# Expert accumulation moved from a GpSimd add to an accumulating DMA issued from the GpSimd queue, with the `acc_added` counts rescaled

A Trainium2 kernel in raw Bass, reviewed for correctness before it was run.

## The reference

~~~python
import numpy as np
import jax
import jax.numpy as jnp
def _softmax(x, axis=-1):
    return jax.nn.softmax(x, axis=axis)
def _gelu(x):
    return jax.nn.gelu(x, approximate=True)
def _silu(x):
    return jax.nn.silu(x)
def _sigmoid(x):
    return jax.nn.sigmoid(x)
def _layernorm(x, axis=-1, eps=1e-05):
    m = jnp.mean(x, axis=axis, keepdims=True)
    v = jnp.var(x, axis=axis, keepdims=True)
    return (x - m) / jnp.sqrt(v + eps)
def _scatter_add(tgt, idx, src, axis=0):
    return tgt.at[idx].add(src)
def _segment_sum(src, seg, n):
    return jax.ops.segment_sum(src, seg, n)
kernel_name = 'mk_recurrent_d1_jaxref_r8_d6ab42'
def setup_inputs(seed: int=0):
    np.random.seed(seed)
    _w = jnp.asarray
    def _L0_attn_setup():
        import jax, jax.numpy as jnp
        import numpy as np
        B, L, D, DIN, S, R, K = (2, 128, 128, 256, 16, 64, 4)
        key = jax.random.key(seed)
        ks = jax.random.split(key, 8)
        f = lambda k, sh, sc: jax.random.normal(k, sh, jnp.float32) * sc
        return {'x': f(ks[0], (B, L, D), 1.0), 'norm_w': jnp.ones((D,), jnp.float32), 'W_in': f(ks[1], (D, 2 * DIN), D ** (-0.5)), 'conv_w': f(ks[2], (DIN, 1, K), 0.5), 'conv_b': jnp.zeros((DIN,), jnp.float32), 'W_x': f(ks[3], (DIN, R + 2 * S), DIN ** (-0.5)), 'W_dt': f(ks[4], (R, DIN), R ** (-0.5)), 'b_dt': f(ks[5], (DIN,), 0.1), 'A_log': jnp.log(jnp.broadcast_to(jnp.arange(1, S + 1, dtype=jnp.float32), (DIN, S))), 'D_skip': jnp.ones((DIN,), jnp.float32), 'W_out': f(ks[6], (DIN, D), DIN ** (-0.5))}
    _L0_attn_in = _L0_attn_setup()
    def _L0_ffn_setup():
        import jax, jax.numpy as jnp
        import numpy as np
        E = 8
        D = 128
        H = 256
        TOP_K = 2
        key = jax.random.key(seed)
        k_x, k_g, k_w1, k_w2 = jax.random.split(key, 4)
        B, S = (4, 256)
        inp = {'input': jax.random.normal(k_x, (B, S, D), dtype=jnp.float32), 'Wg': jax.random.normal(k_g, (D, E), dtype=jnp.float32) * 0.02, 'W1': jax.random.normal(k_w1, (E, D, H), dtype=jnp.float32) * 0.02, 'b1': jnp.zeros((E, H), dtype=jnp.float32), 'W2': jax.random.normal(k_w2, (E, H, D), dtype=jnp.float32) * 0.02, 'b2': jnp.zeros((E, D), dtype=jnp.float32)}
        return inp
    _L0_ffn_in = _L0_ffn_setup()
    _d = {'L0_attn_x': _L0_attn_in['x'], 'L0_attn_norm_w': _L0_attn_in['norm_w'], 'L0_attn_W_in': _L0_attn_in['W_in'], 'L0_attn_conv_w': _L0_attn_in['conv_w'], 'L0_attn_conv_b': _L0_attn_in['conv_b'], 'L0_attn_W_x': _L0_attn_in['W_x'], 'L0_attn_W_dt': _L0_attn_in['W_dt'], 'L0_attn_b_dt': _L0_attn_in['b_dt'], 'L0_attn_A_log': _L0_attn_in['A_log'], 'L0_attn_D_skip': _L0_attn_in['D_skip'], 'L0_attn_W_out': _L0_attn_in['W_out'], 'L0_ffn_Wg': _L0_ffn_in['Wg'], 'L0_ffn_W1': _L0_ffn_in['W1'], 'L0_ffn_b1': _L0_ffn_in['b1'], 'L0_ffn_W2': _L0_ffn_in['W2'], 'L0_ffn_b2': _L0_ffn_in['b2']}
    _x0 = _d['L0_attn_x']
    _d['L0_attn_x'] = jax.random.normal(jax.random.fold_in(jax.random.key(seed), 1), (8, 256, 128), dtype=_x0.dtype)
    del _x0
    return _d
def reference(L0_attn_x, L0_attn_norm_w, L0_attn_W_in, L0_attn_conv_w, L0_attn_conv_b, L0_attn_W_x, L0_attn_W_dt, L0_attn_b_dt, L0_attn_A_log, L0_attn_D_skip, L0_attn_W_out, L0_ffn_Wg, L0_ffn_W1, L0_ffn_b1, L0_ffn_W2, L0_ffn_b2):
    def _L0_attn_ref(x, norm_w, W_in, conv_w, conv_b, W_x, W_dt, b_dt, A_log, D_skip, W_out):
        import jax, jax.numpy as jnp
        import numpy as np
        B, L, D, DIN, S, R, K = (2, 128, 128, 256, 16, 64, 4)
        eps = 1e-05
        xn = x * jax.lax.rsqrt(jnp.mean(x * x, axis=-1, keepdims=True) + eps) * norm_w
        xz = xn @ W_in
        xi, z = jnp.split(xz, 2, axis=-1)
        xt = jnp.transpose(xi, (0, 2, 1))
        xc = jax.lax.conv_general_dilated(xt, conv_w, (1,), [(K - 1, 0)], feature_group_count=DIN)
        xc = jnp.transpose(xc, (0, 2, 1)) + conv_b
        xc = jax.nn.silu(xc)
        xd = xc @ W_x
        dt, Bm, Cm = jnp.split(xd, [R, R + S], axis=-1)
        dt = jax.nn.softplus(dt @ W_dt + b_dt)
        A = -jnp.exp(A_log)
        dA = jnp.exp(dt[..., None] * A)
        dBu = (dt * xc)[..., None] * Bm[:, :, None, :]
        def comb(c1, c2):
            a1, b1 = c1
            a2, b2 = c2
            return (a1 * a2, a2 * b1 + b2)
        _, h = jax.lax.associative_scan(comb, (dA, dBu), axis=1)
        y = jnp.einsum('blds,bls->bld', h, Cm) + D_skip * xc
        y = y * jax.nn.silu(z)
        return x + y @ W_out
    def _L0_ffn_ref(input, Wg, W1, b1, W2, b2):
        import jax, jax.numpy as jnp
        import numpy as np
        E = 8
        D = 128
        H = 256
        TOP_K = 2
        logits = jnp.einsum('bsd,de->bse', input, Wg)
        probs = jax.nn.softmax(logits, axis=-1)
        top_vals, top_idx = jax.lax.top_k(probs, TOP_K)
        top_vals = top_vals / jnp.sum(top_vals, axis=-1, keepdims=True)
        onehot = jax.nn.one_hot(top_idx, E, dtype=input.dtype)
        mask = jnp.sum(onehot, axis=2)
        scores = jnp.sum(onehot * top_vals[..., None], axis=2)
        xm = input[None] * jnp.moveaxis(mask, -1, 0)[..., None]
        h = jnp.einsum('ebsd,edh->ebsh', xm, W1) + b1[:, None, None, :]
        h = jax.nn.relu(h)
        y = jnp.einsum('ebsh,ehd->ebsd', h, W2) + b2[:, None, None, :]
        out = jnp.sum(y * jnp.moveaxis(scores, -1, 0)[..., None], axis=0)
        return out
    x = L0_attn_x
    xn = _layernorm(x, axis=-1)
    s = _L0_attn_ref(xn, L0_attn_norm_w, L0_attn_W_in, L0_attn_conv_w, L0_attn_conv_b, L0_attn_W_x, L0_attn_W_dt, L0_attn_b_dt, L0_attn_A_log, L0_attn_D_skip, L0_attn_W_out)
    g = _silu(_L0_ffn_ref(xn, L0_ffn_Wg, L0_ffn_W1, L0_ffn_b1, L0_ffn_W2, L0_ffn_b2))
    x = x + s * g
    return x
_drawn_inputs = setup_inputs
def setup_inputs(seed=0):
    import zlib
    import numpy as np
    out = dict(_drawn_inputs(seed))
    spreads = {'L0_attn_norm_w': (1.0, 0.6),
     'L0_attn_conv_b': (0.0, 0.8),
     'L0_attn_D_skip': (1.0, 0.6),
     'L0_ffn_b1': (0.0, 0.77),
     'L0_ffn_b2': (0.0, 0.1)}
    factors = {'L0_attn_W_dt': 4.717, 'L0_attn_b_dt': 8.0, 'L0_attn_A_log': 8.0}
    for name, (base, spread) in spreads.items():
        noise = np.random.default_rng([zlib.crc32(name.encode()), seed]).standard_normal(out[name].shape)
        drawn = base * np.exp(spread * noise) if base else spread * noise
        out[name] = jnp.asarray(drawn.astype(out[name].dtype))
    for name, factor in factors.items():
        out[name] = (out[name] * factor).astype(out[name].dtype)
    return out
~~~

## The kernel before

This version passed the check below.

Parts that the change does not touch are left out, as marked.

~~~python
from contextlib import ExitStack
import concourse.bass as bass
from concourse import mybir
ALU = mybir.AluOpType
ACT = mybir.ActivationFunctionType
AX = mybir.AxisListType
F32 = mybir.dt.float32
BF16 = mybir.dt.bfloat16
P = 128
BATCH, SEQ, D = 8, 256, 128
DIN, STATES, RANK, TAPS = 256, 16, 64, 4
EXPERTS, HID = 8, 256
TOP = 2
PADS = EXPERTS - TOP
EPS = 1e-5
TOK = BATCH * SEQ
CH = 512
BPC = CH // SEQ
TPC = CH // P
CHUNKS = TOK // CH
TILES = TOK // P
NORM = [range(0, TPC // 2), range(TPC // 2, TPC), range(TPC, TILES)]
DB = DIN // P
GROUP = 4
GD = P // GROUP
QUADS = STATES // GROUP
BLOCKS = DIN // GD
PAIRS = BLOCKS // 2
PER_CHUNK = QUADS * PAIRS
PER_HALF = PER_CHUNK // DB
HALF_PAIRS = PAIRS // DB
UNITS = CHUNKS * PER_CHUNK
HALF = 2 * PER_CHUNK
DEC_RING, HS_RING, HC_RING, YSC_RING = 4, 3, 4, 2
HB = HID // P
PAD = TAPS - 1
FAR = 1.0e28
V_NW, V_CB, V_BDT, V_DS, V_B1, V_END = 0, 1, 3, 5, 7, 23
PRE_JOBS = ["tr", "xc0", "xc1", "dt", "tn", "v0", "v1", "e0", "e1", "B0", "B1"]
FIRST = [(0, 0), (1, 0), (0, 1), (1, 1), (2, 0), (2, 1), (3, 0), (3, 1)]
EARLY = {
    0: ["gl", "m1b", "m0b", "z1"], 1: ["m0a", "z0"], 3: ["m1a"], 9: ["gs"], 10: ["gb"],
}
TABLE = [{
# ... lines 45 to 63 left out
STEPS = [{
# ... lines 65 to 78 left out
START = {
    "second": [0], "gate": [1, 2, 2, 2, 3, 3, 4, 4, 4, 4, 5, 5, 8], "gate_e": [0], "gate_p": [7], "third": [9],
}
AHEAD = [2, 9, 4, 3, 4, 2, 2, 4, 0, 2, 2, 1, 2, 3, 1, 3, 0, 3, 5, 1, 3, 3, 2, 3, 4, 3, 2, 2, 2, 2, 2, 3]
LEAD = 3
LAG = 7
DVE_EXPERTS = [13, 31]
AUX = 3
FIRST_B = 2
FIRST_SUM = 9
BUSY = {"row": 11, "tr": 2, "xc1": 2}
THIRDS, PIECE = 3, CH * STATES // P
OWN = {"o"} | {f"{a}{i}" for a in "e" for i in range(2)} | {f"y{e}" for e in range(EXPERTS)} | {f"m{e}{b}" for e in range(EXPERTS) for b in "ab"}
SLOTS = {n: [(j, 0) for j in EARLY[n]] for n in EARLY}
# ... lines 93 to 98 left out
SLOTS = {n: SLOTS[n] for n in sorted(SLOTS)}
PRE = [("B", int(j[1])) if j[0] == "B" else (j, 0) for j in PRE_JOBS]
JOBS = PRE + [(j, k) for n in SLOTS for j, k in SLOTS[n] if j[-1] != "<"]
STARTED = {(j[:-1], k) for n in SLOTS for j, k in SLOTS[n] if j[-1] == "<"}
# ... lines 103 to 113 left out
END_SLOT = max(max(SLOTS), CHUNKS * HALF + LAG)
GATE_STEPS = 6
GATE_POOL = 2
# ... lines 117 to 121 left out
def mamba_moe(nc, x, norm_w, W_in, conv_w, conv_b, W_x, W_dt, b_dt, A_log, D_skip, W_out,
              Wg, W1, b1, W2, b2, out):
    with ExitStack() as ctx:
        def sb(name, shape, dt=F32):
            return ctx.enter_context(nc.sbuf_tensor(name, shape, dt))
        def sem(name):
            return ctx.enter_context(nc.semaphore(name))
        x_sb = sb("x_sb", [P, CHUNKS, TPC, D])
        xn = sb("xn", [P, CHUNKS, TPC, D])
        acc = sb("acc", [P, 2, CH])
        s_sb = xn[:, :, :, :].rearrange("p c t d -> p c (t d)")
        xnT = sb("xnT", [P, 2, CH])
# ... lines 134 to 191 left out
        hT = sb("hT", [P, 2, HB, CH])
        ysc = sb("ysc", [P, YSC_RING, CH])
        front = ysc[0:V_BDT, 0, 0:P]
        back = ysc[GD:GD + V_END - V_BDT, 0, 0:P]
        csel = ysc[:, YSC_RING - 1, 0:2 * P].rearrange("p (q i d) -> p q i d", q=2, i=GROUP)
        bc_rows = nc.dram_tensor("bc_rows", [CHUNKS, 2 * STATES, CH], F32, kind="Internal").ap()
        def banks(name, n):
            return ctx.enter_context(nc.psum_tensor(name, [P, n, CH], F32))
# ... lines 200 to 210 left out
        ln_mv, ln_ve, ln_rstd, ln_xn = sem("ln_mv"), sem("ln_ve"), sem("ln_rstd"), sem("ln_xn")
        ln_st, off_done = sem("ln_st"), sem("off_done")
        rms_me, rms_r, rms_xr = sem("rms_me"), sem("rms_r"), sem("rms_xr")
        silu_done, sz_done = sem("silu_done"), sem("sz_done")
        conv_step, silu_first = sem("conv_step"), sem("silu_first")
        last_sg_done, base_done, last_done = sem("last_sg_done"), sem("base_done"), sem("last_done")
        acc_added = sem("acc_added")
        b_in, third_step, third_done = sem("b_in"), sem("third_step"), sem("third_done")
        third_set, third_in = sem("third_set"), [sem(f"third_in{i}") for i in range(2)]
        c_out, c_in = sem("c_out"), [sem(f"c_in{i}") for i in range(2)]
        rep_in, rep_soft = [sem(f"rep_in{i}") for i in range(PAIRS)], sem("rep_soft")
        u_done, far_done, e_far, first_done = sem("u_done"), sem("far_done"), sem("e_far"), sem("first_done")
        padded = sem("padded")
        gate_exp, gate_step, gate_pool = sem("gate_exp"), sem("gate_step"), sem("gate_pool")
        filled = sem("filled")
        act_emptied, dve_emptied = sem("act_emptied"), sem("dve_emptied")
        decay_done, dbu_done, scan_done, hc_done = sem("decay_done"), sem("dbu_done"), sem("scan_done"), sem("hc_done")
        hc_last = sem("hc_last")
        tap_done, convolved = sem("tap_done"), sem("convolved")
        reduced = sem("reduced")
        yg_done, yg_half = sem("yg_done"), sem("yg_half")
        half_emptied, half_filled = sem("half_emptied"), sem("half_filled")
        g_done, sg_done, o_done, stored = sem("g_done"), sem("sg_done"), sem("o_done"), sem("stored")
        N_REP = 16 * 2 * GROUP
        N_SETUP, N_SELECTED = 3, QUADS + DB + 1
        N_FRONT, N_ROWS, N_SOFT, N_PROJ, N_MOE = 2, 1, 2, 3, 3 + TPC
        xv_dram = x.rearrange("b (h p) d -> p (b h) d", p=P)
        ov_dram = out.rearrange("b (h p) d -> p (b h) d", p=P)
        order_a = [job for job in JOBS if not by_dve(*job) and (job[0] != "B" or job[1] < FIRST_B)]
        order_v = [job for job in JOBS if by_dve(*job)]
        def bank_of(job, k):
            return px[JOBS.index((job, k)) % AUX]
        def wait_filled(eng, job, k):
            eng.wait_ge(filled, JOBS.index((job, k)) + 1)
        def tap(t):
            return xi[:, t - 1, :] if t < TAPS - 1 else xr[:, :, :].rearrange("p t d -> p (t d)")
        def wait_emptied(eng, job, k):
            if job == "B" and k >= FIRST_B:
                eng.wait_ge(dbu_done, HALF_PAIRS * (k + 1))
            elif by_dve(job, k):
                eng.wait_ge(dve_emptied, order_v.index((job, k)) + 1)
            else:
                eng.wait_ge(act_emptied, order_a.index((job, k)) + 1)
        def wait_silu(eng, kind, k, b):
            if kind == "z":
                eng.wait_ge(sz_done, DB * k + b + 1)
            elif k == 0:
                eng.wait_ge(silu_first, 1) if b == 0 else wait_emptied(eng, "xc1", 0)
            else:
                eng.wait_ge(silu_done, DB * (k - 1) + b + 1)
        def wait_all_emptied(eng, jobs, k):
            wait_emptied(eng, max(jobs, key=lambda job: JOBS.index((job, k))), k)
        pool_experts = [(k, e) for k in range(CHUNKS) for e in range(EXPERTS) if not by_dve(f"y{e}", k)]
        def wait_added(eng, k, e):
            if e < 0:
                wait_emptied(eng, "gb", k)
            elif by_dve(f"y{e}", k):
                wait_emptied(eng, f"y{e}", k)
            else:
                eng.wait_ge(acc_added, pool_experts.index((k, e)) + 1)
        def wait_replicas(eng, k, pair):
            if (k, pair) == (0, 0):
                wait_emptied(eng, "e1", 0)
            elif (k, pair) == (0, 1):
                eng.wait_ge(rep_in[1], N_REP // 2)
                eng.wait_ge(rep_soft, N_REP // 2)
            else:
                eng.wait_ge(rep_in[pair], N_REP * (k + (pair > 1)) + (N_REP // 2 if pair == 1 else 0))
        def decays(n):
            return 2 * n
        def replicas(eng, q, soft=False):
            b, r = divmod(q * GD, P)
            for i in range(GROUP):
                eng.dma_start(rep[GD * i:GD * (i + 1), q], dt_u[r:r + GD, b])\
                    .then_inc(rep_soft if soft else rep_in[q // 2], 16)
        block = ctx.enter_context(nc.Block())
        @block.sync
        def _(sp):
            sp.dma_start(x_sb[:, 0, 0:TPC // 2], xv_dram[:, 0:TPC // 2, :]).then_inc(x_in[0], 16)
            sp.dma_start(front[V_NW:V_NW + 1, :], norm_w.rearrange("(b p) -> b p", p=P)).then_inc(w_front, 16)
            sp.dma_start(win[:, :], W_in[:, :]).then_inc(w_in, 16)
            sp.dma_start(front[V_CB:V_CB + 2, :], conv_b.rearrange("(b p) -> b p", p=P)).then_inc(w_front, 16)
            sp.dma_start(back[V_B1 - V_BDT:, :], b1.rearrange("e (b p) -> (e b) p", p=P)).then_inc(w_rows, 16)
            sp.dma_start(wx[:, :, :], W_x.rearrange("(b p) n -> p b n", p=P)).then_inc(w_proj, 16)
            sp.dma_start(wdt[0:RANK, :], W_dt[:, :]).then_inc(w_proj, 16)
            for i in range(GROUP):
                sp.dma_start(alog[GD * i:GD * (i + 1)].rearrange("p q j s -> p q (j s)"),
                             A_log.rearrange("(q d) s -> d q s", d=GD)).then_inc(w_alog, 16)
            sp.dma_start(x_sb[:, 1:CHUNKS], xv_dram[:, TPC:TILES, :].rearrange("p (c t) d -> p c t d", t=TPC))\
                .then_inc(x_in[2], 16)
            sp.dma_start(wg[:, :], Wg[:, :]).then_inc(w_proj, 16)
            sp.dma_start(w1[:, :, :], W1.rearrange("e d h -> d e h")).then_inc(w_moe, 16)
            sp.dma_start(w2[:, :, :, :], W2.rearrange("e (b p) d -> p e b d", p=P)).then_inc(w_moe, 16)
            sp.dma_start(wout[:, :, :], W_out.rearrange("(b p) n -> p b n", p=P)).then_inc(w_moe, 16)
            sp.wait_ge(consts, 2)
            for i in range(TPC):
                sp.dma_start(b2d[i * EXPERTS:(i + 1) * EXPERTS, i, :], b2[:, :]).then_inc(w_moe, 16)
            def fetch_rows(k):
                wait_emptied(sp, "dt", k)
                sp.dma_start(bc_rows[k], dtp[RANK:RANK + 2 * STATES, :]).then_inc(c_out, 16)
            def repeat_C(k):
                if k > 0:
                    fetch_rows(k)
                sp.wait_ge(c_out, 16 * (k + 1))
                if k >= 2:
                    sp.wait_ge(hc_done, PER_CHUNK * (k - 1))
                for i in range(GROUP):
                    sp.dma_start(Ct[GD * i:GD * (i + 1), k % 2],
                                 bc_rows[k, STATES:].rearrange("(j s) t -> s j t", s=GROUP)[i].partition_broadcast(GD))\
                        .then_inc(c_in[k % 2], 16)
            def repeat_dt_u(k, pair):
                sp.wait_ge(far_done, DB * k + pair // HALF_PAIRS + 1)
                if k > 0:
                    b = pair // HALF_PAIRS
                    free = PER_CHUNK * (k - 1) + PER_HALF * (b + 1) - HALF_PAIRS + pair % HALF_PAIRS + 1
                    sp.wait_ge(decay_done, decays(free))
                    sp.wait_ge(dbu_done, free)
                for q in (2 * pair, 2 * pair + 1):
                    if (k, q) != (0, 3):
# ... lines 330 to 381 left out
        def _(pool):
# ... lines 383 to 393 left out
            def first_roots():
                for g in range(2):
                    t = slice(NORM[g].start, NORM[g].stop)
                    pool.wait_ge(ln_mv, g + 1)
                    pool.tensor_scalar(me[:, t], mv[:, t, 1], 1.0 + EPS, EPS * EPS, ALU.mult, ALU.add).then_inc(rms_me, 1)
                    pool.wait_ge(rms_me, g + 1)
                    pool.wait_ge(consts, 3)
                    pool.tensor_tensor(rr[:, t], me[:, t], mhalf[:, t], ALU.pow).then_inc(rms_r, 1)
                pool.tensor_scalar(ve[:, 0:TPC], mv[:, 0:TPC, 1], 1.0, EPS, ALU.mult, ALU.add).then_inc(ln_ve, 1)
                pool.wait_ge(ln_ve, 1)
                pool.tensor_tensor(rstd[:, 0:TPC], ve[:, 0:TPC], mhalf[:, 0:TPC], ALU.pow).then_inc(ln_rstd, 1)
# ... lines 405 to 408 left out
            def selectors():
# ... lines 410 to 413 left out
                for j in range(QUADS):
                    at = RANK + GROUP * j
                    pool.tensor_copy(sel[:, j], ident[:, at:at + GROUP, None].to_broadcast([P, GROUP, GD]))\
                        .then_inc(selected, 1)
                pool.tensor_tensor(rsel[:, :], ident[:, 0:GD], ident[:, GD:2 * GD], ALU.add).then_inc(rsel_set, 1)
                for i in range(2, GROUP):
                    pool.wait_ge(rsel_set, i - 1)
                    pool.tensor_tensor(rsel[:, :], rsel[:, :], ident[:, GD * i:GD * (i + 1)], ALU.add)\
                        .then_inc(rsel_set if i < GROUP - 1 else selected, 1)
                pool.wait_ge(expA, 1)
# ... lines 424 to 432 left out
            def third_selectors():
                pool.tensor_tensor(tri[:, :], ident[:, 0:STATES], ident[:, STATES:2 * STATES], ALU.add).then_inc(third_set, 1)
                pool.wait_ge(third_set, 1)
                pool.tensor_tensor(tri[:, :], tri[:, :], ident[:, 2 * STATES:3 * STATES], ALU.add).then_inc(third_set, 1)
                pool.wait_ge(third_set, 2)
                for j in range(QUADS):
                    pool.tensor_copy(tsel[:, j], tri[:, GROUP * j:GROUP * (j + 1), None].to_broadcast([P, GROUP, GD]))\
                        .then_inc(third_set, 1)
            def split_B(k):
                pool.wait_ge(b_in, 16 * (k + 1))
                if k > 0:
                    pool.wait_ge(third_in[(k - 1) % 2], 16 * THIRDS * ((k - 1) // 2 + 1))
                pool.tensor_copy(split[:, 0, :], Bt[:, :]).then_inc(third_step, 1)
                pool.wait_ge(third_step, 3 * k + 1)
                pool.tensor_tensor(Bt[:, :], Bt[:, :], split[:, 0, :], ALU.subtract).then_inc(third_step, 1)
                pool.wait_ge(third_step, 3 * k + 2)
                pool.tensor_copy(split[:, 1, :], Bt[:, :]).then_inc(third_step, 1)
                pool.wait_ge(third_step, 3 * k + 3)
                pool.tensor_tensor(split[:, 2, :], Bt[:, :], split[:, 1, :], ALU.subtract).then_inc(third_done, 1)
            def rest_roots():
                g = 2
                t = slice(NORM[g].start, NORM[g].stop)
                pool.wait_ge(ln_mv, 3)
                pool.tensor_scalar(me[:, t], mv[:, t, 1], 1.0 + EPS, EPS * EPS, ALU.mult, ALU.add).then_inc(rms_me, 1)
                pool.tensor_scalar(ve[:, t], mv[:, t, 1], 1.0, EPS, ALU.mult, ALU.add).then_inc(ln_ve, 1)
                pool.wait_ge(rms_me, 4)
                pool.tensor_tensor(rr[:, t], me[:, t], mhalf[:, t], ALU.pow).then_inc(rms_r, 1)
                pool.wait_ge(ln_ve, 2)
                pool.tensor_tensor(rstd[:, t], ve[:, t], mhalf[:, t], ALU.pow).then_inc(ln_rstd, 1)
                pool.wait_ge(rms_r, 3)
                pool.tensor_scalar(me[:, t], mv[:, t, 0], -1.0, None, ALU.mult).then_inc(rms_me, 1)
                pool.wait_ge(rms_me, 5)
                pool.tensor_tensor(off_r[:, t], me[:, t], rr[:, t], ALU.mult).then_inc(off_done, 1)
                pool.wait_ge(ln_rstd, 2)
                pool.tensor_tensor(off_n[:, t], me[:, t], rstd[:, t], ALU.mult).then_inc(off_done, 1)
            def finish(c):
                pool.wait_ge(g_done, c + 1)
                wait_emptied(pool, "o", c)
                pool.tensor_tensor(s_sb[:, c, :], s_sb[:, c, :], acc[:, c % 2, :], ALU.mult).then_inc(sg_done, 1)
                pool.wait_ge(sg_done, c + 1)
                pool.tensor_tensor(s_sb[:, c, :], s_sb[:, c, :],
                                   x_sb[:, c].rearrange("p t d -> p (t d)"), ALU.add).then_inc(o_done, 1)
            def gate_scores(k):
                pool.wait_ge(gate_step, GATE_STEPS * (k + 1))
                pool.tensor_tensor(gw[:, :, :], gex[:, :, 0:EXPERTS], grest[:, :, 0:EXPERTS], ALU.subtract)\
                    .then_inc(gate_pool, 1)
                pool.wait_ge(gate_pool, GATE_POOL * k + 1)
                pool.tensor_tensor(score[:, k % 2], gw[:, :, :], grs[:, :, None].to_broadcast([P, TPC, EXPERTS]), ALU.mult)\
                    .then_inc(gate_pool, 1)
            def add_tap(k, t):
                sums = xv[:, 1, :].rearrange("p (b t) -> p b t", b=BPC)
                if t < TAPS - 1:
                    pool.wait_ge(tap_done, (TAPS - 1) * (k - 1) + t + 1)
                else:
                    wait_emptied(pool, "xc1", k)
                if t > 1:
                    pool.wait_ge(convolved, (TAPS - 1) * (k - 1) + t - 1)
                pool.tensor_tensor(sums[:, :, t:], sums[:, :, t:], tap(t).rearrange("p (b t) -> p b t", b=BPC)[:, :, 0:SEQ - t],
                                   ALU.add).then_inc(convolved, 1)
            def add_expert(k, e):
                wait_added(pool, k, e - 1)
                wait_emptied(pool, f"y{e}", k)
                pool.tensor_tensor(acc[:, k % 2, :], acc[:, k % 2, :], ysc[:, pool_experts.index((k, e)) % YSC_RING, :],
                                   ALU.add).then_inc(acc_added, 1)
            first_roots()
            selectors()
            pool.wait_ge(far_done, 1)
            replicas(pool, 3, True)
            rest_roots()
            third_selectors()
            for n in range(END_SLOT + 2):
                for job, k in SLOTS.get(n - 1, []):
                    if job[0] == "y" and job[-1] != "<" and not by_dve(job, k):
                        add_expert(k, int(job[1]))
                if n % 2 == 1 and n // 2 < UNITS - 1:
                    times_C(pool, n // 2)
                for k, i in steps_at(n, "taps"):
                    add_tap(k, i + 1)
                for k, b in steps_at(n, "times_dt"):
                    times_dt(pool, k, b)
                for k, b in steps_at(n, "far"):
                    set_far(pool, k, b)
                for k, _ in steps_at(n, "gate_p"):
                    gate_scores(k)
                for k, _ in steps_at(n, "third"):
                    split_B(k)
                for k, _ in steps_at(n, "finish"):
                    finish(k - 2)
            finish(CHUNKS - 2)
            k = CHUNKS - 1
            pool.wait_ge(g_done, k + 1)
            for h in range(2):
                t = slice(h * CH // 2, (h + 1) * CH // 2)
                pool.tensor_tensor(s_sb[:, k, t], s_sb[:, k, t], acc[:, k % 2, t], ALU.mult).then_inc(last_sg_done, 1)
                pool.wait_ge(last_sg_done, h + 1)
                pool.tensor_tensor(s_sb[:, k, t], s_sb[:, k, t],
                                   x_sb[:, k].rearrange("p t d -> p (t d)")[:, t], ALU.add).then_inc(base_done, 1)
        @block.scalar
        def _(act):
            act.dma_start(x_sb[:, 0, TPC // 2:TPC], xv_dram[:, TPC // 2:TPC, :]).then_inc(x_in[1], 16)
            act.dma_start(hc[:, 0].rearrange("p a b -> p (a b)"),
                          conv_w.rearrange("d a k -> (a d k)").partition_broadcast(P)).then_inc(w_row, 16)
            act.dma_start(cw[:, :, :], conv_w.rearrange("(b p) a k -> p b (a k)", p=P)).then_inc(w_tap, 16)
            act.preload_act_table_set("exp_and_others")
            act.wait_ge(vec_t, 1)
            act.activation(cols[:, 0:V_BDT], pdbu[:, 2, 0:V_BDT], ACT.Copy).then_inc(vec_c, 1)
            act.wait_ge(vec_c, 1)
            def decay(n, i):
                k, j, pair = place(n)
                if j == 0 and i == 0:
                    wait_replicas(act, k, pair)
                if n >= DEC_RING:
                    act.wait_ge(scan_done, n - DEC_RING + 1)
                q = 2 * pair + i
                act.activation(dec[:, n % DEC_RING, i, :], rep[:, q, 0, :], ACT.Exp, scale=negA[:, q, j:j + 1])\
                    .then_inc(decay_done, 1)
            def silu_of_experts(k):
                wait_added(act, k, EXPERTS - 1)
                act.activation(acc[:, k % 2, :], acc[:, k % 2, :], ACT.Silu).then_inc(g_done, 1)
            def silu(k):
                act.preload_act_table_set("silu_and_others")
                wait_all_emptied(act, ("xc0", "xc1"), k)
                act.wait_ge(convolved, (TAPS - 1) * k)
# ... lines 556 to 581 left out
            def empty(job, k):
# ... lines 583 to 588 left out
                if (job, k) == ("tr", 0):
                    act.wait_ge(tr_half, 1)
                    act.activation(xrT[:, 0, PAD:PAD + SEQ], src[:, 0:SEQ], ACT.Copy, scale=cols[:, V_NW:V_NW + 1])\
                        .then_inc(xr_half, 1)
                wait_filled(act, job, k)
                if job == "tn":
                    ins = act.activation(xnT[:, k % 2], src[:, :], ACT.Copy)
                elif (job, k) == ("tr", 0):
                    ins = act.activation(xrT[:, 1, PAD:PAD + SEQ], py[:, 0, SEQ:CH], ACT.Copy, scale=cols[:, V_NW:V_NW + 1])
                elif job == "tr":
                    if k > 0:
                        act.wait_ge(filled, max(JOBS.index((other, k - 1)) for other in ("xc0", "xc1", "z0", "z1")) + 1)
                    ins = act.activation(xrT[:, :, PAD:PAD + SEQ], src[:, :].rearrange("p (b t) -> p b t", b=BPC),
                                         ACT.Copy, scale=cols[:, V_NW:V_NW + 1])
                elif job in ("z0", "z1"):
                    b = int(job[1])
                    if k == 0:
                        ins = act.activation(sz[:, k, b], src[:, :], ACT.Copy)
                    else:
                        ins = act.activation(zr[:, b, :], src[:, :], ACT.Copy)
                elif job in ("xc0", "xc1"):
                    b = int(job[2])
                    if k == 0:
                        ins = act.activation(xc[:, k, b], src[:, :], ACT.Silu, bias=cols[:, V_CB + b:V_CB + b + 1])
                    elif b == 0:
                        ins = act.activation(xv[:, b, :], src[:, :], ACT.Identity, bias=cols[:, V_CB + b:V_CB + b + 1])
                    else:
                        act.activation(xv[:, b, :], src[:, :], ACT.Identity, scale=cw[:, b, TAPS - 1:TAPS],
                                       bias=cols[:, V_CB + b:V_CB + b + 1]).then_inc(tap_done, 1)
                        for t in range(1, TAPS):
                            ins = act.activation(tap(t), src[:, :], ACT.Copy, scale=cw[:, b, TAPS - 1 - t:TAPS - t])
                            if t < TAPS - 1:
                                ins.then_inc(tap_done, 1)
                elif job == "dt":
                    if k > 0:
                        act.wait_ge(c_out, 16 * k)
                        wait_filled(act, "B", QUADS - 1)
                    ins = act.activation(dtp[0:RANK + 2 * STATES, :], src[0:RANK + 2 * STATES, :], ACT.Copy)
                elif job in ("v0", "v1"):
                    b = int(job[1])
                    for pair in range(b * HALF_PAIRS, (b + 1) * HALF_PAIRS) if k > 0 else ():
                        wait_replicas(act, k - 1, pair)
                    ins = act.activation(dt_u[:, b, 0, :], src[:, :], ACT.Softplus, bias=cols[:, V_BDT + b:V_BDT + b + 1])
                elif job in ("e0", "e1"):
                    i = int(job[1])
                    act.wait_ge(negated, GROUP)
                    act.wait_ge(e_far, i + 1)
                    act.activation(dec[:, 0, i, :], src[:, :], ACT.Exp, scale=negA[:, i, 0:1]).then_inc(decay_done, 1)
                    act.activation(dec[:, 1, i, :], src[:, :], ACT.Exp, scale=negA[:, i, 1:2]).then_inc(decay_done, 1)
                    ins = act.activation(rep[:, i, 0, :], src[:, :], ACT.Copy)
                elif job == "B":
                    ins = act.activation(B_first[:, k, :], src[:, :], ACT.Copy)
                elif job == "gs":
                    ins = act.activation(sT[:, :], src[0:TPC * EXPERTS, 0:P], ACT.Copy)
                elif job[0] == "y":
                    e = int(job[1])
                    act.wait_ge(gate_pool, GATE_POOL * (k + 1))
                    m = pool_experts.index((k, e))
                    if m >= YSC_RING:
                        act.wait_ge(acc_added, m - YSC_RING + 1)
                    for i in range(TPC):
                        t = slice(i * D, (i + 1) * D)
                        ins = act.activation(ysc[:, m % YSC_RING, t], src[:, t], ACT.Copy, scale=score[:, k % 2, i, e:e + 1])
                elif job == "gb":
                    if k >= 2:
                        act.wait_ge(sg_done, k - 1)
                    ins = act.activation(acc[:, k % 2, :], src[:, :], ACT.Copy)
                else:
                    e, b = int(job[1]), "ab".index(job[2])
                    if e >= 2:
                        wait_filled(act, f"y{e - 2}", k)
                    elif k > 0:
                        wait_filled(act, f"y{e + EXPERTS - 2}", k - 1)
                    ins = act.activation(hT[:, e % 2, b, :], src[:, :], ACT.Relu,
                                         bias=cols[:, V_B1 + HB * e + b:V_B1 + HB * e + b + 1])
                ins.then_inc(act_emptied, 1)
                if job == "v1":
                    act.preload_act_table_set("exp_and_others")
            def gate_e(k):
                wait_emptied(act, "gl", k)
                act.wait_ge(padded, 1)
                if k > 0:
                    act.wait_ge(gate_pool, GATE_POOL * k)
                act.activation(gex[:, :, 0:EXPERTS], glc[:, :, :], ACT.Exp).then_inc(gate_exp, 1)
            for job, k in PRE:
                if job == "xc0":
                    normalise(0)
                    act.wait_ge(vec_t, 2)
                    act.activation(cols[:, V_BDT:], pdbu[:, 2, V_BDT:V_END], ACT.Copy).then_inc(vec_c, 1)
                    act.wait_ge(vec_c, 2)
                    act.wait_ge(w_alog, 16 * GROUP)
                    act.activation(alog[:, :, :, :], alog[:, :, :, :], ACT.Exp).then_inc(expA, 1)
                    act.preload_act_table_set("silu_and_others")
                empty(job, k)
                if job == "xc0":
                    wait_emptied(act, "xc0", 0)
                    act.activation(xc[:, 0, 0], xv[:, 0], ACT.Silu).then_inc(silu_first, 1)
                if job == "e1":
                    act.wait_ge(dbu_done, 1)
                    act.activation(rep[:, 0:2, 1, :], pdbu[:, 2:4, :], ACT.Copy).then_inc(u_copied, 1)
            for n in range(2, LEAD):
                for i in range(2):
                    decay(n, i)
            for n in range(END_SLOT + 1):
                if n // 2 + LEAD < UNITS:
                    decay(n // 2 + LEAD, n % 2)
                for k, _ in steps_at(n, "gate_e"):
                    gate_e(k)
                for k, _ in steps_at(n, "silu"):
                    silu(k)
                for k, _ in steps_at(n, "scale_rows"):
                    scale_rows(k)
                for k, _ in steps_at(n, "normalise"):
                    normalise(k)
                for job, k in SLOTS.get(n, []):
                    empty(job, k)
                for _ in steps_at(n, "last_table"):
                    assert n >= 2 * (UNITS - LEAD) - 1
                    act.preload_act_table_set("silu_and_others")
# ... lines 708 to 711 left out
        def _(dve):
# ... lines 713 to 747 left out
            dve.wait_ge(vec_c, 1)
            dve.tensor_scalar(x0, src, cw[:, 0, TAPS - 1:TAPS], cols[:, V_CB:V_CB + 1], ALU.mult, ALU.add)\
                .then_inc(conv_step, 1)
            for t in range(1, TAPS):
                dve.wait_ge(conv_step, t)
                ins = dve.scalar_tensor_tensor(x0[:, :, t:], src[:, :, 0:SEQ - t], cw[:, 0, TAPS - 1 - t:TAPS - t],
                                               x0[:, :, t:], ALU.mult, ALU.add)
                ins.then_inc(*((conv_step, 1) if t < TAPS - 1 else (dve_emptied, 1)))
            weigh_taps(0)
            stats(2)
            def gate(k):
# ... lines 759 to 776 left out
                dve.wait_ge(padded, 2)
                dve.tensor_reduce(gtop[:, :, 0:TOP], gvs[:, :, 0:TOP, None], AX.X, ALU.add).then_inc(gate_step, 1)
                yield
                dve.tensor_reduce(gs2[:, :], gvs[:, :, 0:TOP], AX.X, ALU.add).then_inc(gate_step, 1)
                yield
                dve.wait_ge(gate_step, done + 4)
# ... lines 783 to 789 left out
            def times_B(n):
# ... lines 791 to 798 left out
                if m < FIRST_B:
                    wait_emptied(dve, "B", m)
                    B = B_first[:, m, :]
                else:
                    wait_filled(dve, "B", m)
                    B = bank_of("B", m)
# ... lines 805 to 807 left out
            def first_unit(i):
# ... lines 809 to 812 left out
                dve.wait_ge(decay_done, 2 * i + 1)
                ins = dve.tensor_tensor_scan(hs[:, 0, i, :], dec[:, 0, i, :], pdbu[:, i, :], 0.0, ALU.mult, ALU.add)
                if i == 1:
                    ins.then_inc(scan_done, 1)
            def scan(n):
# ... lines 818 to 825 left out
                dve.tensor_tensor_scan(states.rearrange("p b t -> p (b t)"),
                                       dec[:, n % DEC_RING].rearrange("p b t -> p (b t)"),
                                       pdbu[:, at:at + 2, :].rearrange("p b t -> p (b t)"), 0.0, ALU.mult, ALU.add)\
                    .then_inc(scan_done, 1)
            def times_C_last():
# ... lines 831 to 850 left out
            def empty(job, k):
# ... lines 852 to 857 left out
                if job == "o" and k == CHUNKS - 1:
                    dve.wait_ge(g_done, k + 1)
                    dve.wait_ge(sg_done, k)
                    for h in range(2):
# ... lines 862 to 864 left out
                        else:
                            wait_filled(dve, job, k)
                        dve.tensor_tensor(acc[:, (k - 1) % 2, t], (pdbu[:, 2], src)[h][:, t], acc[:, k % 2, t], ALU.mult)\
                            .then_inc(half_emptied if h == 0 else dve_emptied, 1)
                        dve.wait_ge(*((half_emptied, 1) if h == 0 else (dve_emptied, len(order_v))))
                        dve.wait_ge(base_done, h + 1)
                        dve.tensor_tensor(s_sb[:, k, t], s_sb[:, k, t], acc[:, (k - 1) % 2, t], ALU.add).then_inc(last_done, 1)
                    return
                if job == "o":
                    dve.tensor_tensor(s_sb[:, k, :], src[:, :], xn[:, k].rearrange("p t d -> p (t d)"),
                                      ALU.add).then_inc(dve_emptied, 1)
                    return
                e = int(job[1])
                wait_added(dve, k, e - 1)
                dve.wait_ge(gate_pool, GATE_POOL * (k + 1))
                for i in range(TPC):
                    t = slice(i * D, (i + 1) * D)
                    last = dve.scalar_tensor_tensor(acc[:, k % 2, t], src[:, t], score[:, k % 2, i, e:e + 1],
                                                    acc[:, k % 2, t], ALU.mult, ALU.add)
                last.then_inc(dve_emptied, 1)
            times_dt(dve, 0, 0)
# ... lines 886 to 913 left out
        def _(pe):
# ... lines 915 to 960 left out
            def fill(job, k):
                started, job = job[-1] == "<", job.rstrip("<")
                second = not started and (job, k) in STARTED
                j = JOBS.index((job, k))
                dst = px[j % AUX]
                if j >= AUX:
# ... lines 967 to 1054 left out
                elif job[0] == "m":
                    e, b = int(job[1]), "ab".index(job[2])
                    wait_emptied(pe, "tn", k)
                    if k == 0:
# ... lines 1059 to 1103 left out
_INS = ["L0_attn_x", "L0_attn_norm_w", "L0_attn_W_in", "L0_attn_conv_w", "L0_attn_conv_b", "L0_attn_W_x",
        "L0_attn_W_dt", "L0_attn_b_dt", "L0_attn_A_log", "L0_attn_D_skip", "L0_attn_W_out",
        "L0_ffn_Wg", "L0_ffn_W1", "L0_ffn_b1", "L0_ffn_W2", "L0_ffn_b2"]
def kernel(**inputs):
# ... lines 1108 to 1112 left out
    for name in _INS:
        a = np.ascontiguousarray(inputs[name])
        arrays[f"in_{name}"] = a
        args.append(nc.dram_tensor(f"in_{name}", a.shape, mybir.dt.from_np(a.dtype), kind="ExternalInput").ap())
    args.append(nc.dram_tensor("out_0", (BATCH, SEQ, D), F32, kind="ExternalOutput").ap())
# ... lines 1118 to 1121 left out
~~~

## The change

Each scaled expert output that ScalarE leaves in the `ysc` ring is now added into `acc` by a DMA with `accum_op=ALU.add`, instead of by a GpSimd `tensor_tensor`. GpSimd only waits and issues the transfer, so it is free for the `times_C`, tap and gating work while the DMA engines do the add. A DMA raises its semaphore by 16, so both waits on `acc_added` are multiplied by 16. The serial order over the experts and the two-slot `ysc` ring are kept.

~~~diff
--- before.py
+++ after.py
@@ -266,9 +266,9 @@
                 wait_emptied(eng, "gb", k)
             elif by_dve(f"y{e}", k):
                 wait_emptied(eng, f"y{e}", k)
             else:
-                eng.wait_ge(acc_added, pool_experts.index((k, e)) + 1)
+                eng.wait_ge(acc_added, 16 * (pool_experts.index((k, e)) + 1))
         def wait_replicas(eng, k, pair):
             if (k, pair) == (0, 0):
                 wait_emptied(eng, "e1", 0)
             elif (k, pair) == (0, 1):
@@ -491,10 +491,10 @@
                                    ALU.add).then_inc(convolved, 1)
             def add_expert(k, e):
                 wait_added(pool, k, e - 1)
                 wait_emptied(pool, f"y{e}", k)
-                pool.tensor_tensor(acc[:, k % 2, :], acc[:, k % 2, :], ysc[:, pool_experts.index((k, e)) % YSC_RING, :],
-                                   ALU.add).then_inc(acc_added, 1)
+                pool.dma_start(acc[:, k % 2, :], ysc[:, pool_experts.index((k, e)) % YSC_RING, :], accum_op=ALU.add)\
+                    .then_inc(acc_added, 16)
             first_roots()
             selectors()
             pool.wait_ge(far_done, 1)
             replicas(pool, 3, True)
@@ -644,9 +644,9 @@
                     e = int(job[1])
                     act.wait_ge(gate_pool, GATE_POOL * (k + 1))
                     m = pool_experts.index((k, e))
                     if m >= YSC_RING:
-                        act.wait_ge(acc_added, m - YSC_RING + 1)
+                        act.wait_ge(acc_added, 16 * (m - YSC_RING + 1))
                     for i in range(TPC):
                         t = slice(i * D, (i + 1) * D)
                         ins = act.activation(ysc[:, m % YSC_RING, t], src[:, t], ACT.Copy, scale=score[:, k % 2, i, e:e + 1])
                 elif job == "gb":
~~~

## The check

The check is the build for the chip, then a run in the instruction-level simulator with its race detector on. The run must end, and the outputs must be finite and agree with the reference within bounds. The ways it can end:

A. it passes
B. a data race: two accesses to the same memory (SBUF, PSUM or DRAM) that nothing orders, a PSUM bank conflict among them
C. a semaphore race: a wait that different increments can meet, or an increment or clear that is not ordered with a wait and can change what the wait sees
D. deadlock or hang: instructions wait on each other for ever, whether the build finds the cycle, the simulator stops, or the run times out
E. NaN or inf turns up in an output or on the way
F. wrong values: finite, but they differ from the reference by more than the check allows
G. a read of memory that was never written or still holds another tile's data, or an access out of bounds
H. the build refuses the kernel: no space, an operand or instruction that the hardware rules do not allow, or a check of the builder such as low-precision accumulation
I. the chip stops the program with an error

## The review, before the run

**Form of the transfer.** Source and destination are both `[128, 512]` fp32 in SBUF, with no cast. The Trainium skill's DMA page allows accumulation only on the GpSimd path, and this is `pool.dma_start`. GpSimd already issues plain DMAs in `replicas(pool, 3, True)`. Whether the builder takes `accum_op` in this form is a small open risk.

**Counts.** `DVE_EXPERTS = [13, 31]` reads as (1,5) and (3,7), which leaves 30 pool experts: indices 0–7, 8–14, 15–22 and 23–29. The last target is 16·30 = 480, and `rep_in` already reaches 512. `wait_added`, the ring wait and the increment are all scaled. No other use of `acc_added` is visible.

**`acc` inside a chunk.** `add_expert(k, e)` first runs `wait_added(pool, k, e - 1)`, so accumulate e is issued only after e-1 has delivered all 16. Around the VectorE expert (1,5), VectorE waits for index 12, and GpSimd waits for `y5` emptied before issuing index 13. No two accumulates on one half of `acc` overlap.

**`acc` across chunks.** `gb` of chunk k waits `sg_done, k - 1`. That follows `finish(k-2)`, hence `g_done` and the last add of chunk k-2. `silu_of_experts` waits for expert 7. Safe as long as the waits mean what they say.

**`ysc` reads.** ScalarE writes the slot and GpSimd waits `wait_emptied(pool, f"y{e}", k)` before issuing. Safe. Reuse rests on `act.wait_ge(acc_added, 16 * (m - YSC_RING + 1))`, which must mean that DMA m-2 has finished.

**Chunk boundary, the least trusted place.** For e = 0, `wait_added(pool, k, -1)` becomes `wait_emptied(eng, "gb", k)`. It does not wait for the previous chunk's expert 7. The old adds were instructions on one engine, so their increments came in program order. A DMA is asynchronous, and the skill's DMA page says that DMAs from one queue are not ordered in completion and that, where two in flight share a semaphore, a wait for the first one's count can pass before the first has landed.

Take chunks 2 and 3:
- Index 22 is (2,7), index 23 is (3,0) and index 24 is (3,1).
- Before emptying `y0` of chunk 3 (m = 23), ScalarE waits for 16·22 = 352, which covers only indices 0–21.
- GpSimd then needs only `gb` and `y0` of chunk 3, and issues DMA 23. Nothing has waited for DMA 22.
- For m = 24 ScalarE waits for 16·23 = 368. Sixteen increments above 352 can be any mix from DMAs 22 and 23.
- If the wait passes early, ScalarE overwrites `ysc` slot 0 while DMA 22 still reads it.

**Possible closing edges.** The only other consumer of (2,7) is `silu_of_experts(2)`. `finish(CHUNKS - 2)` comes after the loop, and the only later silu table load is `last_table`, asserted at n >= 121. That should be well after `y0` of chunk 3. `gb` of chunk 3 waits for `sg_done` 2, which covers chunks 0 and 1 only. The `m0`/`m1` waits are on PE fills. None of these orders DMA 22 before DMA 23. Boundaries 0→1 and 1→2 depend on whether `silu` of a later chunk precedes `y0`, and that schedule is elided.

Elsewhere the kernel avoids this pattern. `c_in[k % 2]` and `third_in` alternate two semaphores, and `rep_soft` is kept apart from `rep_in`. In simulated time DMA 22 probably lands long before 23 is issued, so values would be right. A race detector that works by ordering should still object to the shared semaphore.

**Deadlock.** The chain of waits has the same shape as before, and every target is reached. No cycle is added.

**Numerics.** fp32 adds in the same expert order; nothing new.

Chances: A 21%, B 8%, C 58%, D 2%, E 1%, F 2%, G 1%, H 6%, I 1%.

Forecast: C

## The result

The version failed with a semaphore race.

~~~text
SemaphoreRace: Activation (I-1582) waits for semaphore $142 acc_added >= 368, which can be met by Pool (I-705) (incremented it to 368) and also by Pool (I-720) (incremented it to 384): on hardware the wait may pass after either.
~~~

## The repair

A later version passed the same check. Against the failing version:

~~~diff
--- before.py
+++ after.py
@@ -208,19 +208,19 @@
         rows_half, tr_half, xr_half = sem("rows_half"), sem("tr_half"), sem("xr_half")
         u_spread, u_copied = sem("u_spread"), sem("u_copied")
         vec_t, vec_c, expA, negated = sem("vec_t"), sem("vec_c"), sem("expA"), sem("negated")
         ln_mv, ln_ve, ln_rstd, ln_xn = sem("ln_mv"), sem("ln_ve"), sem("ln_rstd"), sem("ln_xn")
         ln_st, off_done = sem("ln_st"), sem("off_done")
         rms_me, rms_r, rms_xr = sem("rms_me"), sem("rms_r"), sem("rms_xr")
         silu_done, sz_done = sem("silu_done"), sem("sz_done")
         conv_step, silu_first = sem("conv_step"), sem("silu_first")
         last_sg_done, base_done, last_done = sem("last_sg_done"), sem("base_done"), sem("last_done")
-        acc_added = sem("acc_added")
+        acc_added = [sem(f"acc_added{i}") for i in range(2)]
         b_in, third_step, third_done = sem("b_in"), sem("third_step"), sem("third_done")
         third_set, third_in = sem("third_set"), [sem(f"third_in{i}") for i in range(2)]
         c_out, c_in = sem("c_out"), [sem(f"c_in{i}") for i in range(2)]
         rep_in, rep_soft = [sem(f"rep_in{i}") for i in range(PAIRS)], sem("rep_soft")
         u_done, far_done, e_far, first_done = sem("u_done"), sem("far_done"), sem("e_far"), sem("first_done")
         padded = sem("padded")
         gate_exp, gate_step, gate_pool = sem("gate_exp"), sem("gate_step"), sem("gate_pool")
         filled = sem("filled")
         act_emptied, dve_emptied = sem("act_emptied"), sem("dve_emptied")
@@ -255,25 +255,28 @@
             if kind == "z":
                 eng.wait_ge(sz_done, DB * k + b + 1)
             elif k == 0:
                 eng.wait_ge(silu_first, 1) if b == 0 else wait_emptied(eng, "xc1", 0)
             else:
                 eng.wait_ge(silu_done, DB * (k - 1) + b + 1)
         def wait_all_emptied(eng, jobs, k):
             wait_emptied(eng, max(jobs, key=lambda job: JOBS.index((job, k))), k)
         pool_experts = [(k, e) for k in range(CHUNKS) for e in range(EXPERTS) if not by_dve(f"y{e}", k)]
+        def wait_sum(eng, k, e):
+            mine = [pair for pair in pool_experts if pair[0] % 2 == k % 2]
+            eng.wait_ge(acc_added[k % 2], 16 * (mine.index((k, e)) + 1))
         def wait_added(eng, k, e):
             if e < 0:
                 wait_emptied(eng, "gb", k)
             elif by_dve(f"y{e}", k):
                 wait_emptied(eng, f"y{e}", k)
             else:
-                eng.wait_ge(acc_added, 16 * (pool_experts.index((k, e)) + 1))
+                wait_sum(eng, k, e)
         def wait_replicas(eng, k, pair):
             if (k, pair) == (0, 0):
                 wait_emptied(eng, "e1", 0)
             elif (k, pair) == (0, 1):
                 eng.wait_ge(rep_in[1], N_REP // 2)
                 eng.wait_ge(rep_soft, N_REP // 2)
             else:
                 eng.wait_ge(rep_in[pair], N_REP * (k + (pair > 1)) + (N_REP // 2 if pair == 1 else 0))
         def decays(n):
@@ -487,19 +490,19 @@
                     wait_emptied(pool, "xc1", k)
                 if t > 1:
                     pool.wait_ge(convolved, (TAPS - 1) * (k - 1) + t - 1)
                 pool.tensor_tensor(sums[:, :, t:], sums[:, :, t:], tap(t).rearrange("p (b t) -> p b t", b=BPC)[:, :, 0:SEQ - t],
                                    ALU.add).then_inc(convolved, 1)
             def add_expert(k, e):
                 wait_added(pool, k, e - 1)
                 wait_emptied(pool, f"y{e}", k)
                 pool.dma_start(acc[:, k % 2, :], ysc[:, pool_experts.index((k, e)) % YSC_RING, :], accum_op=ALU.add)\
-                    .then_inc(acc_added, 16)
+                    .then_inc(acc_added[k % 2], 16)
             first_roots()
             selectors()
             pool.wait_ge(far_done, 1)
             replicas(pool, 3, True)
             rest_roots()
             third_selectors()
             for n in range(END_SLOT + 2):
                 for job, k in SLOTS.get(n - 1, []):
                     if job[0] == "y" and job[-1] != "<" and not by_dve(job, k):
@@ -639,19 +642,19 @@
                 elif job == "B":
                     ins = act.activation(B_first[:, k, :], src[:, :], ACT.Copy)
                 elif job == "gs":
                     ins = act.activation(sT[:, :], src[0:TPC * EXPERTS, 0:P], ACT.Copy)
                 elif job[0] == "y":
                     e = int(job[1])
                     act.wait_ge(gate_pool, GATE_POOL * (k + 1))
                     m = pool_experts.index((k, e))
                     if m >= YSC_RING:
-                        act.wait_ge(acc_added, 16 * (m - YSC_RING + 1))
+                        wait_sum(act, *pool_experts[m - YSC_RING])
                     for i in range(TPC):
                         t = slice(i * D, (i + 1) * D)
                         ins = act.activation(ysc[:, m % YSC_RING, t], src[:, t], ACT.Copy, scale=score[:, k % 2, i, e:e + 1])
                 elif job == "gb":
                     if k >= 2:
                         act.wait_ge(sg_done, k - 1)
                     ins = act.activation(acc[:, k % 2, :], src[:, :], ACT.Copy)
                 else:
                     e, b = int(job[1]), "ab".index(job[2])
~~~

## Which parts matter

Each of these was run through the same check:

- only the part of the repair at lines 264 to 264 (from `def wait_added(eng, k, e):`) of the failing version: failed with a semaphore race, as before

## Why

`add_expert` turned the eighth-expert-to-next-chunk handover into two asynchronous transfers on one counter. Each accumulate now ends in `.then_inc(acc_added, 16)`, and waits compare against totals such as `16 * (pool_experts.index((k, e)) + 1)`. Such a total identifies a particular DMA only if the next DMA is issued after the previous one is known to be complete.

Inside a chunk that holds. `add_expert` begins with `wait_added(pool, k, e - 1)`, which makes GpSimd wait for the previous sum. At e = 0 it becomes `wait_emptied(eng, "gb", k)`, which for chunk 3 says nothing about expert 7 of the chunk before.

The numbers match one boundary. If `DVE_EXPERTS = [13, 31]` means (1,5) and (3,7), chunks 0 to 2 hold 8 + 7 + 8 = 23 pool experts. Index 22 is then (2,7), whose increment ends at 16·23 = 368. Index 23 is (3,0), ending at 384. Those are the message's two values. GpSimd issues (3,0) after `gb` and `y0` of chunk 3. `gb` of chunk 3 waits for `sg_done` 2, which covers `finish(0)` and `finish(1)` only. The ring wait before emptying `y0` is 16·22 = 352. No printed line holds (3,0) back until (2,7) has landed, so a wait for 368 can be met with increments from either.

Two of the printed ScalarE waits have the target 368: the ring wait for m = 24, `act.wait_ge(acc_added, 16 * (m - YSC_RING + 1))`, and `wait_added(act, k, EXPERTS - 1)` in `silu_of_experts(2)`. The message does not say which one I-1582 is.

The old `tensor_tensor` version had the same chunk boundary and passed. Its adds were instructions of one engine raising the counter by 1. The boundary became a race when the adder became a DMA.

The repair makes `acc_added` a pair of semaphores indexed by `k % 2`. The increment goes to `acc_added[k % 2]`, and `wait_sum` counts only chunks of that parity. Now (2,7) takes `acc_added[0]` from 240 to 256, and (3,0) takes `acc_added[1]` from 112 to 128. The wait for (2,7) can be met by nothing but (2,7).

Reuse within one parity is ordered by existing code. `gb` of chunk k waits `sg_done, k - 1`, which follows `finish(k-2)`, its wait on `g_done`, and so `silu_of_experts(k-2)`, which waited for the last sum. DMAs (2,7) and (3,0) may still overlap, but they use different halves of `acc` and different `ysc` slots (22 % 2 and 23 % 2). This is a cure and does not merely silence the check.

The part tried alone, at the insertion before `def wait_added(eng, k, e):`, only defines `wait_sum`. It emits no instruction, and the run failed as before. The remaining edits (declaration, increment, both waits) depend on each other and were not run separately.

An alternative is to make GpSimd wait for (k-1, 7) before issuing (k, 0), keeping one semaphore. That is not run, and it could delay the first add of each chunk after the first.

Not settled: which wait was I-1582, and why the tool named 368 rather than 128 or 240, the same sums at the earlier boundaries. Those may be ordered by lines left out, or may simply not have been reported first.

## On a chip

It could do harm on a chip. The Trainium skill's DMA page says each engine of a transfer adds 1 on its own and that two DMAs in flight sharing a semaphore can let a wait pass early, which was observed on trn2 in one test program. Here ScalarE could then overwrite a `ysc` slot that (2,7) is still reading, or, if `silu_of_experts(2)` comes before ScalarE's ring wait for 384 (m = 25), run `Silu` on an `acc` half still missing part of its last expert; these consequences follow from the code, and how often they would happen is not shown.

## The review in hindsight

The forecast was right, and so was the cause. The deciding step was to follow `wait_added` at e = 0, where it "does not wait for the previous chunk's expert 7", and then put numbers on it: index 22 at 368, index 23 next, and a ScalarE wait for 368 at m = 24. The message repeats the 368 and names Activation as the waiter. Comparing with the paired semaphores `c_in[k % 2]` and `third_in` also pointed at the form the repair took.

There is one real gap. The review treated `silu_of_experts(2)` only as "the only other consumer of (2,7)" that might supply an ordering edge. Its own wait, `wait_added(act, k, EXPERTS - 1)`, also comes to 16·23 = 368. It is open to the same race if ScalarE reaches it before its ring wait for 384 (m = 25), which cannot be met until both (2,7) and (3,0) have landed; the place of the call is left out. An early pass there would feed an incomplete sum to `Silu`. Listing every wait with that target would have shown two candidates for the reported instruction.

The closing argument that `silu_of_experts(2)` comes late ("should be well after `y0` of chunk 3") leaned on a schedule not visible in the code; the review hedged it, and the result agrees with the missing order.

## What to carry to other kernels

When an engine instruction becomes a DMA, rescaling the waits by 16 is not enough: the engine's program order no longer orders the completions behind one counter. For every pair of consecutive increments, find the wait that holds the second DMA back until the first has landed, and look hardest at the first trip of each outer loop, where the chain is often replaced by another condition. If no such wait exists and some wait names a total between the two increments, add it or, where the transfers touch different bytes, give those that can be in flight together separate semaphores, and check that reuse of each one is ordered by other waits. Separate semaphores do not order the data: accumulating DMAs onto the same bytes still need a wait between them.
